# A change to a kernel

A Trainium2 kernel in Tile. Each change is traced through the code before it is run; then its result is given, and at the end why.

## The inputs

The reference program's inputs, by name, type and shape:

~~~text
x: float32 [8, 256, 32, 32]
L0_conv_ln_w: float32 [4, 256]
L0_conv_ln_b: float32 [4, 256]
L0_conv_in_proj_w: float32 [4, 1024, 256]
L0_conv_conv_w: float32 [4, 512, 4]
L0_conv_conv_b: float32 [4, 512]
L0_conv_x_proj_w: float32 [4, 48, 512]
L0_conv_dt_proj_w: float32 [4, 512, 16]
L0_conv_dt_proj_b: float32 [4, 512]
L0_conv_A_log: float32 [4, 512, 16]
L0_conv_D: float32 [4, 512]
L0_conv_out_proj_w: float32 [4, 256, 512]
L0_conv_se_w1: float32 [64, 256]
L0_conv_se_b1: float32 [64]
L0_conv_se_w2: float32 [256, 64]
L0_conv_se_b2: float32 [256]
L0_conv_bn_w: float32 [256]
L0_conv_bn_b: float32 [256]
L1_conv_w_proj: float32 [256, 768]
L1_conv_b_proj: float32 [768]
L1_conv_w_out: float32 [256, 256]
L1_conv_b_out: float32 [256]
L2_conv_Wq: float32 [256, 256]
L2_conv_bq: float32 [256]
L2_conv_Wk: float32 [256, 256]
L2_conv_bk: float32 [256]
L2_conv_Wv: float32 [256, 256]
L2_conv_bv: float32 [256]
L2_conv_gamma: float32 [1]
L3_conv_Wq: float32 [256, 256]
L3_conv_bq: float32 [256]
L3_conv_Wk: float32 [256, 256]
L3_conv_bk: float32 [256]
L3_conv_Wv: float32 [256, 256]
L3_conv_bv: float32 [256]
L3_conv_Wo: float32 [256, 256]
L3_conv_bo: float32 [256]
~~~

## The kernel

This version passes the check below. Parts that the changes do not touch are left out, as marked.

~~~python
import math
from contextlib import ExitStack
from itertools import chain
import numpy as np
import concourse.bass as bass
import concourse.tile as tile
from concourse import mybir
from concourse._compat import with_exitstack
from concourse.masks import make_identity
F32 = mybir.dt.float32
AF = mybir.ActivationFunctionType
ALU = mybir.AluOpType
AX = mybir.AxisListType
PSUM = bass.MemoryType.PSUM
DRAM = bass.MemoryType.DRAM
P = 128
B, C, HW = 8, 256, 1024
CT = C // P
T = 512
NCH = HW // T
NL, DI, DS, DTR, K = 4, 512, 16, 16, 4
DT = DI // P
NG = 2
TT = HW // P
H = P // 2
NB = T // P
NGR = DS // NG
X_B, X_C, XP = 32, 96, 112
V_CW, V_CB, V_DB, V_AL, V_D, V_LW, V_LB, V_N = 0, 16, 20, 24, 88, 92, 94, 96
G_SEB2, G_BNW, G_BNB, G_BQ1, G_BK1, G_BO1, G_BQ2, G_BK2, G_BQ3, G_BK3, G_BO3, G_N = range(0, 24, 2)
class InOrder:
    def __init__(self, tc, engine):
        self.tc, self.engine = tc, engine
    def __getattr__(self, name):
        def call(*args, **kwargs):
            return self.tc.keep_in_program_order(getattr(self.engine, name)(*args, **kwargs))
        return call
class Engines:
    def __init__(self, tc):
        nc = tc.nc
        self.tensor, self.vector, self.scalar, self.gpsimd = (InOrder(tc, e) for e in (nc.tensor, nc.vector, nc.scalar, nc.gpsimd))
        self.sync = nc.sync
LAG_Y = 3
PARTS = ("ct", "a", "bx0", "da0", "y", "z", "bx1", "da1", "b", "hc", "c", "d")
BESIDE_SCAN = (
    ("weights", 2, (0, 2, 2, 7)),
    ("onward", 1, (1, 3, 6, 8, 8, 16, 21, 25, 27, 31, 35, 35, 41, 45, 46, 51)),
    ("turn", 1, (46, 49, 56, 58)),
    ("outward", -1, (6, 13, 16, 20, 23, 30, 32, 33, 37, 41, 48, 50, 53, 53, 61)),
    ("inward", 2, (0, 0, 3, 10, 15, 19, 19, 29, 29, 34, 40, 43, 44, 44, 44, 46, 49, 59, 63)),
)
DIAGONALS = (12, 20, 36, 40, 44, 48, 52, 56)
def mamba_phase(tc, ctx, a, spill, ident, gvec, stats):
    nc = Engines(tc)
    cst = ctx.enter_context(tc.tile_pool(name="m_cst", bufs=1))
    wp = ctx.enter_context(tc.tile_pool(name="m_w", bufs=1))
    wk1 = ctx.enter_context(tc.tile_pool(name="m_wk1", bufs=1))
    wk2 = ctx.enter_context(tc.tile_pool(name="m_wk2", bufs=2))
    wk5 = ctx.enter_context(tc.tile_pool(name="m_wk5", bufs=5))
    wk3 = ctx.enter_context(tc.tile_pool(name="m_wk3", bufs=3))
    dgp = ctx.enter_context(tc.tile_pool(name="m_dg", bufs=NGR + 2))
    dap = ctx.enter_context(tc.tile_pool(name="m_da", bufs=8))
    drp = ctx.enter_context(tc.tile_pool(name="m_dr", bufs=3, space=DRAM))
    dr1 = ctx.enter_context(tc.tile_pool(name="m_dr1", bufs=1, space=DRAM))
    ps_b = ctx.enter_context(tc.tile_pool(name="m_psb", bufs=2, space=PSUM))
    ps_y = ctx.enter_context(tc.tile_pool(name="m_psy", bufs=1, space=PSUM))
    ps_m = ctx.enter_context(tc.tile_pool(name="m_psm", bufs=2, space=PSUM))
    mean_w = cst.tile([P, P], F32, name="mean_w")
    nc.gpsimd.memset(mean_w, 1.0 / C)
    eps = cst.tile([P, 1], F32, name="eps")
    nc.gpsimd.memset(eps, 1e-5)
    twin = cst.tile([P, H], F32, name="twin")
    for r in range(2):
        nc.vector.tensor_copy(twin[r * H:(r + 1) * H, :], ident[r * H:(r + 1) * H, r * H:(r + 1) * H])
    HALF = H * NB * H * NG
    diagonals = [dr1.tile([(NGR + 1) * 2 * HALF], F32, name=f"diagonals{k}") for k in range(2)]
    zero = wk1.tile([P, CT, T], F32, name="zero", tag="res")[:, 0, :]
    nc.gpsimd.memset(zero, 0.0)
    for d in diagonals:
        for g in range(NGR + 1):
            nc.sync.dma_start(d[g * 2 * HALF:(g + 1) * 2 * HALF].rearrange("(p r) -> p r", p=P), zero)
    se1 = cst.tile([P, CT, 64], F32, name="se1")
    nc.sync.dma_start(se1, a["se_w1"])
    se2 = cst.tile([64, C], F32, name="se2")
    nc.sync.dma_start(se2, a["se_w2"])
    seb1 = cst.tile([64, 1], F32, name="seb1")
    nc.sync.dma_start(seb1, a["se_b1"])
    seb2 = cst.tile([P, CT], F32, name="seb2")
    nc.scalar.activation(seb2, gvec[:, G_SEB2:G_SEB2 + CT], AF.Identity, scale=-1.0)
    def weights(s):
        l = s["l"]
        if (s["b"], s["c"]) != (0, 0):
            return
        w = layers[l] = {}
        v = w["vec"] = wp.tile([P, V_N], F32, name=f"vec{l}", tag="vec", bufs=2)
        nc.sync.dma_start(v, a["m_vec"][l])
        w["in"] = wp.tile([P, CT, 2 * DI], F32, name=f"win{l}", tag="win")
        nc.sync.dma_start(w["in"], a["m_in"][l])
        yield
        w["A"] = wp.tile([P, DT * DS], F32, name=f"A{l}", tag="A", bufs=2)
        nc.scalar.activation(w["A"], v[:, V_AL:V_AL + DT * DS], AF.Exp)
        nc.scalar.activation(w["A"], w["A"], AF.Identity, scale=-1.0)
        yield
        w["dd"] = wp.tile([P, DT, H], F32, name=f"dd{l}", tag="dd", bufs=2)
        for j in range(DT):
            nc.gpsimd.tensor_scalar_mul(w["dd"][:, j, :], twin, v[:, V_D + j:V_D + j + 1])
        yield
        ps = ps_m.tile([P, T], F32, name=f"pib{l}", tag="mm")
        for e in range(2 * DT):
            for k in range(CT):
                nc.tensor.matmul(ps[:, e:e + 1], lhsT=w["in"][:, k, e * P:(e + 1) * P], rhs=v[:, V_LB + k:V_LB + k + 1],
                                 start=(k == 0), stop=(k == CT - 1))
        w["ib"] = wp.tile([P, 2 * DT], F32, name=f"ib{l}", tag="ib")
        nc.scalar.copy(w["ib"], ps[:, :2 * DT])
        w["nb"] = wp.tile([P, DT], F32, name=f"nb{l}", tag="nb")
        nc.scalar.activation(w["nb"], w["ib"][:, :DT], AF.Identity, scale=-1.0)
        w["cb"] = wp.tile([P, DT], F32, name=f"cb{l}", tag="cb")
        taps = v[:, V_CW:V_CW + DT * K].rearrange("p (j k) -> p k j", k=K)
        nc.gpsimd.tensor_tensor(w["cb"], taps[:, 0, :], taps[:, 1, :], ALU.add)
        for k in range(2, K):
            nc.gpsimd.tensor_tensor(w["cb"], w["cb"], taps[:, k, :], ALU.add)
        nc.gpsimd.tensor_tensor(w["cb"], w["cb"], w["ib"][:, :DT], ALU.mult)
        nc.gpsimd.tensor_tensor(w["cb"], w["cb"], v[:, V_CB:V_CB + DT], ALU.add)
        yield
        for k in range(CT):
            nc.scalar.activation(w["in"][:, k, :], w["in"][:, k, :], AF.Identity, scale=v[:, V_LW + k:V_LW + k + 1])
    def x_weights(l, w):
        w["x"] = wp.tile([P, DT, XP], F32, name=f"wx{l}", tag="wx")
        nc.sync.dma_start(w["x"], a["m_x"][l])
    def dt_weights(l, w):
        w["dt"] = wp.tile([H + DTR, DI], F32, name=f"wdt{l}", tag="wdt")
        for r in range(2):
            nc.sync.dma_start(w["dt"][r * H:r * H + DTR, :], a["m_dt"][l])
    def out_weights(l, w):
        w["out"] = wp.tile([P, DT, C], F32, name=f"wo{l}", tag="wo")
        nc.sync.dma_start(w["out"], a["m_out"][l])
    def exp_ln_table():
        nc.scalar.preload_act_table_set("natural_log_exp_and_others")
    def tokens(t):
        return t.rearrange("p (b h t) -> p h b t", h=2, b=NB)
    def halves(t):
        return t.rearrange("p (h b t) -> p h b t", h=2, b=NB)
    def inward(s):
        l, u, b, c, st = s["l"], s["name"], s["b"], s["c"], s["st"]
        w = s["w"] = layers[l]
        if "x" not in w:
            x_weights(l, w)
        x = load_x(s, "x")
        yield
        pmu = ps_m.tile([P, T], F32, name=f"pmu{u}", tag="mm")
        for k in range(CT):
            nc.tensor.matmul(pmu, lhsT=mean_w, rhs=x[:, k, :], start=(k == 0), stop=(k == CT - 1))
        xn = wk1.tile([P, CT, T], F32, name=f"xn{u}", tag="xn")
        nc.vector.tensor_tensor(xn, x, pmu.unsqueeze(1).to_broadcast([P, CT, T]), ALU.subtract)
        yield
        sq = wk1.tile([P, CT, T], F32, name=f"sq{u}", tag="sq")
        nc.scalar.activation(sq, xn, AF.Square)
        yield
        pvar = ps_m.tile([P, T], F32, name=f"pvar{u}", tag="mm")
        for k in range(CT):
            nc.tensor.matmul(pvar, lhsT=mean_w, rhs=sq[:, k, :], start=(k == 0), stop=(k == CT - 1))
        nc.scalar.activation(pvar, pvar, AF.Ln, bias=eps)
        nc.scalar.activation(pvar, pvar, AF.Exp, scale=-0.5)
        yield
        nc.vector.tensor_tensor(xn, xn, pvar.unsqueeze(1).to_broadcast([P, CT, T]), ALU.mult)
        yield
        def in_proj(e):
            ps = ps_m.tile([P, T], F32, name=f"pin{u}_{e}", tag="mm")
            for k in range(CT):
                nc.tensor.matmul(ps, lhsT=w["in"][:, k, e * P:(e + 1) * P], rhs=xn[:, k, :],
                                 start=(k == 0), stop=(k == CT - 1))
            return ps
        if c == 0:
            st["tail"] = [wk2.tile([P, DT, K - 1], F32, name=f"tail{u}_{h}", tag=f"tail{h}") for h in range(NCH)]
            nc.gpsimd.tensor_copy(st["tail"][0], w["nb"].unsqueeze(2).to_broadcast([P, DT, K - 1]))
        tail = st["tail"][c]
        head = wk1.tile([P, DT, K - 1], F32, name=f"head{u}", tag="head")
        more = wk1.tile([P, DT, K - 1], F32, name=f"more{u}", tag="more")
        taps = w["vec"][:, V_CW:V_CW + DT * K].rearrange("p (j k) -> p j k", k=K)
        nc.gpsimd.tensor_tensor(head, tail, taps[:, :, 0:1].to_broadcast([P, DT, K - 1]), ALU.mult)
        for k in range(1, K - 1):
            n = K - 1 - k
            nc.gpsimd.tensor_tensor(more[:, :, :n], tail[:, :, k:], taps[:, :, k:k + 1].to_broadcast([P, DT, n]), ALU.mult)
            nc.gpsimd.tensor_tensor(head[:, :, :n], head[:, :, :n], more[:, :, :n], ALU.add)
        xin = s["xin"] = []
        for q in range(DT // 2):
            xin.append(wk5.tile([P, 2, T], F32, name=f"xin{u}_{q}", tag="xin"))
            for i in range(2):
                j = 2 * q + i
                ps = in_proj(j)
                nc.scalar.activation(xin[q][:, i, :], ps, AF.Identity, scale=taps[:, j, K - 1:K], bias=w["cb"][:, j:j + 1])
                if c == 0:
                    nc.scalar.copy(st["tail"][1][:, j, :], ps[:, T - K + 1:])
                yield
                for k in range(K - 1):
                    n = K - 1 - k
                    nc.vector.scalar_tensor_tensor(xin[q][:, i, n:], ps[:, :T - n], taps[:, j, k:k + 1], xin[q][:, i, n:], ALU.mult, ALU.add)
                yield
            nc.gpsimd.tensor_tensor(xin[q][:, :, :K - 1], xin[q][:, :, :K - 1], head[:, 2 * q:2 * q + 2, :], ALU.add)
        sz = s["sz"] = wk3.tile([P, DT, T], F32, name=f"sz{u}", tag="sz")
        for e in range(DT):
            ps = in_proj(DT + e)
            nc.scalar.activation(sz[:, e, :], ps, AF.Identity, bias=w["ib"][:, DT + e:DT + e + 1])
            yield
        for q in range(DT // 2):
            nc.scalar.activation(xin[q], xin[q], AF.Silu)
        nc.scalar.activation(sz, sz, AF.Silu)
        exp_ln_table()
        yield
        pp = ps_m.tile([P, T], F32, name=f"pp{u}", tag="mm")
        for i in range(DT):
            nc.tensor.matmul(pp[:XP, :], lhsT=w["x"][:, i, :], rhs=xin[i // 2][:, i % 2, :], start=(i == 0), stop=(i == DT - 1))
        proj = s["proj"] = wk1.tile([XP, T], F32, name=f"proj{u}", tag="proj")
        nc.scalar.copy(tokens(proj), halves(pp[:XP, :]))
        cd = s["cd"] = drp.tile([DS, T], F32, name=f"cdr{u}", tag="cdr")
        for h in range(2):
            nc.sync.dma_start(halves(cd)[:, h], tokens(proj[X_C:X_C + DS, :])[:, h])
        yield
    def onward(s):
        w, u, xin, proj = s["w"], s["name"], s["xin"], s["proj"]
        if "dt" not in w:
            dt_weights(s["l"], w)
        def col(i):
            return w["vec"][:, i:i + 1]
        pb = ps_m.tile([P, NB, DS], F32, name=f"pb{u}", tag="mm")
        for k in range(NB):
            nc.tensor.transpose(pb[:, k, :], proj[X_B:X_B + DS, k * P:(k + 1) * P], ident[X_B:X_B + DS, X_B:X_B + DS])
        bt = s["bt"] = wk1.tile([P, NB, DS], F32, name=f"bt{u}", tag="bt")
        nc.scalar.copy(bt, pb)
        scatter(s)
        yield
        s["dt"], s["dtx"], s["dtxT"], s["dg"] = [], [], [], []
        for q in range(DT // 2):
            dt = wk3.tile([P, 2, T], F32, name=f"dt{u}_{q}", tag="dt")
            s["dt"].append(dt)
            e = wk1.tile([P, 2, T], F32, name=f"e{u}_{q}", tag="e")
            pds = [ps_m.tile([P, T], F32, name=f"pd{u}_{q}_{r}", tag="mm") for r in range(2)]
            for r in range(2):
                i = 2 * q + r
                nc.tensor.matmul(pds[r], lhsT=w["dt"][r * H:r * H + DTR, i * P:(i + 1) * P], rhs=tokens(proj[r * H:r * H + DTR, :]),
                                 start=True, stop=True)
            for r in range(2):
                nc.scalar.activation(e[:, r, :], pds[r], AF.Abs, bias=col(V_DB + 2 * q + r))
                nc.scalar.activation(dt[:, r, :], pds[r], AF.Relu, bias=col(V_DB + 2 * q + r))
            yield
            nc.scalar.activation(e, e, AF.Exp, scale=-1.0)
            one = wk1.tile([P, 2, T], F32, name=f"one{u}_{q}", tag="one")
            nc.scalar.activation(one, e, AF.Identity, bias=1.0)
            yield
            ln = wk1.tile([P, 2, T], F32, name=f"ln{u}_{q}", tag="sq")
            nc.scalar.activation(ln, one, AF.Ln)
            nc.scalar.activation(one, one, AF.Identity, scale=-1.0, bias=1.0)
            yield
            nc.gpsimd.tensor_tensor(e, e, one, ALU.add)
            yield
            nc.gpsimd.tensor_tensor(e, e, ln, ALU.add)
            yield
            nc.gpsimd.tensor_tensor(dt, dt, e, ALU.add)
            yield
            dtx = wk1.tile([P, 2, T], F32, name=f"dtx{u}_{q}", tag="dtx")
            for i in range(2):
                nc.gpsimd.tensor_tensor(tokens(dtx[:, i, :]), halves(dt[:, i, :]), halves(xin[q][:, i, :]), ALU.mult)
            s["dtx"].append(dtx)
            yield
    def turn(s):
        u = s["name"]
        for q in range(DT // 2):
            dtxT = wk3.tile([P, 2, NB, P], F32, name=f"dtxT{u}_{q}", tag="dtxT")
            s["dtxT"].append(dtxT)
            for i in range(2):
                pt = ps_m.tile([P, NB, P], F32, name=f"pt{u}_{q}_{i}", tag="mm")
                for k in range(NB):
                    nc.tensor.transpose(pt[:, k, :], s["dtx"][q][:, i, k * P:(k + 1) * P], ident)
                nc.scalar.copy(dtxT[:, i, :, :], pt)
                yield
    def scatter(s):
        d = s["dgd"] = diagonals[s["n"] % len(diagonals)]
        for h in range(2):
            for k in range(NB):
                at = h * HALF + k * H * NG
                to = d[at:at + NGR * 2 * HALF].rearrange("(g r) -> g r", g=NGR)[:, :H * (NB * H * NG + NG)]
                to = to.rearrange("g (p r) -> p g r", p=H)[:, :, :NG]
                nc.sync.dma_start(to, s["bt"][h * H:(h + 1) * H, k, :].rearrange("p (g j) -> p g j", j=NG))
    def diagonal(s):
        g = len(s["dg"])
        dg = dgp.tile([P, NB, H, NG], F32, name=f"dg{s['name']}_{g}", tag="dg")
        nc.sync.dma_start(dg, s["dgd"][g * 2 * HALF:(g + 1) * 2 * HALF].rearrange("(p b t j) -> p b t j", p=P, b=NB, t=H))
        s["dg"].append(dg)
    def load_x(s, what):
        x = wk2.tile([P, CT, T], F32, name=f"{what}{s['name']}", tag="x")
        b, c = s["b"], s["c"]
        src = a["x"][b].rearrange("(k p) t -> p k t", p=P)[:, :, c * T:(c + 1) * T] if s["l"] == 0 else spill[b][c]
        nc.sync.dma_start(x, src)
        return x
    def outward(s):
        w, u, b, c, st = s["w"], s["name"], s["b"], s["c"], s["st"]
        x = load_x(s, "xo")
        yield
        for m in range(CT):
            po = ps_m.tile([P, T], F32, name=f"po{u}_{m}", tag="mm")
            for i in range(DT):
                nc.tensor.matmul(po, lhsT=w["out"][:, i, m * P:(m + 1) * P], rhs=s["sz"][:, i, :],
                                 start=(i == 0), stop=(i == DT - 1))
                if i == 1:
                    yield
            nc.vector.tensor_tensor(x[:, m, :], po, x[:, m, :], ALU.add)
            if m < CT - 1:
                yield
        nc.sync.dma_start(spill[b][c], x)
        if s["l"] < NL - 1:
            return
        if c == 0:
            st["sm"] = wk2.tile([P, NCH, CT], F32, name=f"sm{b}", tag="sm")
        nc.vector.tensor_reduce(st["sm"][:, c, :], x, AX.X, ALU.add)
        yield
        if c < NCH - 1:
            return
        p1 = ps_m.tile([P, T], F32, name=f"se1_{b}", tag="mm")
        for k in range(CT * NCH):
            nc.tensor.matmul(p1[:64, 0:1], lhsT=se1[:, k % CT, :], rhs=st["sm"][:, k // CT, k % CT:k % CT + 1],
                             start=(k == 0), stop=(k == CT * NCH - 1))
        g1 = wk2.tile([64, 1], F32, name=f"g1_{b}", tag="g1")
        nc.scalar.activation(g1, p1[:64, 0:1], AF.Relu, scale=1.0 / HW, bias=seb1)
        yield
        p2 = ps_m.tile([P, T], F32, name=f"se2_{b}", tag="mm")
        for m in range(CT):
            nc.tensor.matmul(p2[:, m:m + 1], lhsT=se2[:, m * P:(m + 1) * P], rhs=g1, start=True, stop=True)
        g2 = wk2.tile([P, CT], F32, name=f"g2_{b}", tag="g2")
        for m in range(CT):
            nc.scalar.activation(g2[:, m:m + 1], p2[:, m:m + 1], AF.Exp, scale=-1.0, bias=seb2[:, m:m + 1])
        nc.scalar.activation(g2, g2, AF.Identity, bias=1.0)
        yield
        nc.vector.reciprocal(g2, g2)
        for h in range(NCH):
            y = x if h == c else wk2.tile([P, CT, T], F32, name=f"sx{b}_{h}", tag="x")
            if h != c:
                nc.sync.dma_start(y, spill[b][h])
            r = wk1.tile([P, CT, T], F32, name=f"res{b}_{h}", tag="res")
            nc.sync.dma_start(r, a["x"][b].rearrange("(k p) t -> p k t", p=P)[:, :, h * T:(h + 1) * T])
            yield
            for m in range(CT):
                nc.scalar.activation(y[:, m, :], y[:, m, :], AF.Identity, scale=g2[:, m:m + 1])
            yield
            nc.gpsimd.tensor_tensor(y, y, r, ALU.add)
            yield
            for m in range(CT):
                nc.vector.bn_stats(stats[:, m, (b * NCH + h) * 6:(b * NCH + h + 1) * 6], y[:, m, :])
            nc.sync.dma_start(spill[b][h], y)
            yield
    def forced(s, q, g, i):
        bx = ps_b.tile([P, T, NG], F32, name=f"bx{s['name']}_{q}_{g}_{i}", tag="bx")
        for k in range(NB):
            for h in range(2):
                for r in range(2):
                    t = h * (T // 2) + k * H
                    nc.tensor.matmul(bx[r * H:(r + 1) * H, t:t + H, :], lhsT=s["dtxT"][q][h * H:(h + 1) * H, i, k, r * H:(r + 1) * H],
                                     rhs=s["dg"][g][h * H:(h + 1) * H, k, :, :], start=True, stop=True)
        return bx
    def decays(s, q, g, i):
        das = []
        for j in range(NG):
            da = dap.tile([P, T], F32, name=f"da{s['name']}_{q}_{g}_{i}_{j}", tag="da")
            nn = (2 * q + i) * DS + NG * g + j
            nc.scalar.activation(da, s["dt"][q][:, i, :], AF.Exp, scale=s["w"]["A"][:, nn:nn + 1])
            das.append(da)
        return das
    def summed(s, q, g, j, h):
        if g == 0 and j == 0:
            s["y"] = [ps_y.tile([P, T], F32, name=f"y{s['name']}_{q}_{r}", tag=f"y{r}") for r in range(2)]
            for r in range(2):
                for i in range(2):
                    nc.tensor.matmul(s["y"][r][i * H:(i + 1) * H, :], lhsT=s["w"]["dd"][r * H:(r + 1) * H, 2 * q + i, :],
                                     rhs=s["xin"][q][r * H:(r + 1) * H, i, :], start=True, stop=False)
        for r in range(2):
            for i in range(2):
                nc.tensor.matmul(s["y"][r][i * H:(i + 1) * H, :], lhsT=twin[r * H:(r + 1) * H, :], rhs=h[r * H:(r + 1) * H, i, j, :],
                                 start=False, stop=(g == NGR - 1 and j == NG - 1))
    def gate(s, q):
        for r in range(2):
            z = s["sz"][:, 2 * q + r, :]
            nc.vector.tensor_tensor(z, s["y"][r], z, ALU.mult)
    units = []
    for l in range(NL):
        for b in range(B):
            st = {}
            for c in range(NCH):
                units.append({"l": l, "b": b, "c": c, "st": st, "n": len(units), "name": f"{l}_{b}_{c}", "last": (b, c) == (B - 1, NCH - 1)})
    steps = [(s, q, g) for s in units for q in range(DT // 2) for g in range(NGR)]
    per_unit = len(steps) // len(units)
    das, cts, hs = {}, {}, {}
    def broadcast(i):
        s, q, g = steps[i]
        ct = cts[i] = wk3.tile([P, NG, T], F32, name=f"ct{s['name']}_{q}_{g}", tag="ct")
        nc.sync.dma_start(ct, s["cd"][NG * g:NG * (g + 1), :].partition_broadcast(P))
    def decay(i, k):
        das[i, k] = decays(*steps[i], k)
    def state(i, k, bx):
        s, q, g = steps[i]
        if k == 0:
            hs[i] = wk3.tile([P, 2, NG, T], F32, name=f"h{s['name']}_{q}_{g}", tag="h", bufs=4)
        c, st = s["c"], s["st"]
        if c == 0 and "h" not in st:
            st["h"] = wk2.tile([P, DT // 2, NGR, 2, NG], F32, name=f"hc{s['name']}", tag="hc")
        for j in range(NG):
            init = 0.0 if c == 0 else st["h"][:, q, g, k, j:j + 1]
            nc.vector.tensor_tensor_scan(hs[i][:, k, j, :], das[i, k][j], bx[:, :, j], init, ALU.mult, ALU.add)
    def product(i):
        s, q, g = steps[i]
        h = hs[i]
        if s["c"] < NCH - 1:
            nc.vector.tensor_reduce(s["st"]["h"][:, q, g, :, :], h[:, :, :, T - 1:T], AX.X, ALU.add)
        nc.gpsimd.tensor_tensor(h, h, cts.pop(i).unsqueeze(1).to_broadcast([P, 2, NG, T]), ALU.mult)
    layers = {}
    stages = {"weights": weights, "inward": inward, "onward": onward, "turn": turn, "outward": outward}
    side = {}
    def beside(n, slot):
        for what, d, when in BESIDE_SCAN:
            if not 0 <= n + d < len(units) or slot not in when:
                continue
            s = units[n + d]
            if slot == when[0]:
                side[what] = stages[what](s)
            for _ in range(when.count(slot)):
                next(side[what], None)
            if slot == when[-1]:
                for _ in side.pop(what):
                    pass
                if what == "turn" and "out" not in s["w"]:
                    out_weights(s["l"], s["w"])
        if slot in DIAGONALS and 0 <= n + 1 < len(units):
            diagonal(units[n + 1])
    for i in range(-2 * per_unit, len(steps) + per_unit):
# ... lines 433 to 457 left out
ATT_W = ("wq1", "wk1", "wv1", "wo1", "wq2", "wk2", "wv2", "wq3", "wk3", "wv3", "wo3")
def bn_scale(nc, cst, gvec, stats):
    eps = cst.tile([P, 1], F32, name="eps2")
    nc.gpsimd.memset(eps, 1e-5)
    mv = cst.tile([P, CT, 2], F32, name="mv")
    bsc = cst.tile([P, CT], F32, name="bsc")
    for m in range(CT):
        nc.vector.bn_aggr(mv[:, m, :], stats[:, m, :])
    nc.scalar.activation(bsc, mv[:, :, 1], AF.Ln, bias=eps)
    nc.scalar.activation(bsc, bsc, AF.Exp, scale=-0.5)
    nc.vector.tensor_tensor(bsc, bsc, gvec[:, G_BNW:G_BNW + CT], ALU.mult)
    return mv, bsc
LAG = {1: 1, 2: 1}
PARTS_H = {1: ("fs", "z", "fo", "0", "1", "2"), 2: ("0", "fs", "fo", "z", "1", "2")}
BESIDE_H = {
# ... lines 473 to 477 left out
PIECES = 52
def attention_phase(tc, ctx, a, spill, ident, gvec, stats, out, top):
    nc = Engines(tc)
    cst = ctx.enter_context(tc.tile_pool(name="f_cst", bufs=1))
    xp = ctx.enter_context(tc.tile_pool(name="f_x", bufs=4))
    qp = ctx.enter_context(tc.tile_pool(name="f_q", bufs=3))
    kp = ctx.enter_context(tc.tile_pool(name="f_k", bufs=2))
    pp = ctx.enter_context(tc.tile_pool(name="f_p", bufs=8))
    zp = ctx.enter_context(tc.tile_pool(name="f_z", bufs=3))
    l2 = ctx.enter_context(tc.tile_pool(name="f_l2", bufs=2))
    sp = ctx.enter_context(tc.tile_pool(name="f_s", bufs=2))
    ps_s = ctx.enter_context(tc.tile_pool(name="f_pss", bufs=2, space=PSUM))
    ps_o = ctx.enter_context(tc.tile_pool(name="f_pso", bufs=4, space=PSUM))
    def load(name, shape, src):
        t = cst.tile(shape, F32, name=name)
        nc.sync.dma_start(t, src)
        return t
    xs = {}
    def load_x(b):
        x = xs[b] = xp.tile([P, CT, HW], F32, name=f"fx{b}", tag="x")
        for h in range(NCH):
            nc.sync.dma_start(x[:, :, h * T:(h + 1) * T], spill[b][h])
    load_x(0)
    w = {k: load(k, [P, CT, C], a[k]) for k in ("wq1", "wk1", "wv1")}
    bv = {1: load("bv1", [P, C], a["bv1"].partition_broadcast(P))}
    ones = cst.tile([P, 64], F32, name="ones")
    nc.gpsimd.memset(ones, 1.0)
    ok = cst.tile([P, T], F32, name="ok")
    nc.gpsimd.memset(ok, 1.0)
    mv, bsc = bn_scale(nc, cst, gvec, stats)
    nmu = cst.tile([P, CT], F32, name="nmu")
    nc.scalar.activation(nmu, mv[:, :, 0], AF.Identity, scale=-1.0)
    def gcol(i):
        return gvec[:, i:i + 1]
    def project(name, wt, m, x, half):
        ps = ps_o.tile([P, T], F32, name=name, tag="o")
        for k in range(CT):
            nc.tensor.matmul(ps, lhsT=wt[:, k, m * P:(m + 1) * P], rhs=x[:, k, half * T:(half + 1) * T],
                             start=(k == 0), stop=(k == CT - 1))
        return ps
    def qkv(n, b, x, bq, bk, s):
        u = f"{n}_{b}"
        q = s["q"] = qp.tile([P, CT, HW], F32, name=f"fq{u}", tag="q")
        k = s["k"] = kp.tile([P, CT, HW], F32, name=f"fk{u}", tag="k") if bk is not None else None
        v = s["v"] = qp.tile([P, TT, C], F32, name=f"fv{u}", tag="v")
        for m in range(CT):
            for dst, wn, bias in ((q, "wq", bq), (k, "wk", bk)):
                if dst is None:
                    continue
                for half in range(2):
                    ps = project(f"f{wn}{u}_{m}_{half}", w[f"{wn}{n}"], m, x, half)
                    nc.vector.tensor_scalar(dst[:, m, half * T:(half + 1) * T], ps, bias[:, m:m + 1], None, ALU.add)
                    yield
        for t in range(0, TT, 2):
            ps = ps_o.tile([P, 2, C], F32, name=f"fwv{u}_{t}", tag="o")
            for j in range(2):
                for kc in range(CT):
                    nc.tensor.matmul(ps[:, j, :], lhsT=x[:, kc, (t + j) * P:(t + j + 1) * P], rhs=w[f"wv{n}"][:, kc, :],
                                     start=(kc == 0), stop=(kc == CT - 1))
            nc.vector.tensor_tensor(v[:, t:t + 2, :], ps, bv[n].unsqueeze(1).to_broadcast([P, 2, C]), ALU.add)
            yield
    def heads(n, b, s, D, scale):
# ... lines 540 to 544 left out
        def weights(i):
            m, half, kt = steps[i]
            scs = [ps_s.tile([P, 2, T], F32, name=f"fs{u}_{i}_{j}", tag="s") for j in range(pairs)]
            for h in range(2 * pairs):
                r = h * D
                nc.tensor.matmul(scs[h // 2][:, h % 2, :], lhsT=k[r:r + D, m, kt * P:(kt + 1) * P], rhs=q[r:r + D, m, half * T:(half + 1) * T],
                                 start=True, stop=True)
            ps = probs[i] = []
            for j in range(pairs):
                p = pp.tile([P, 2, T], F32, name=f"fp{u}_{i}_{j}", tag="p")
                nc.scalar.activation(p, scs[j], AF.Exp, scale=scale)
                ps.append(p)
        def product(i):
            m, half, kt = steps[i]
            if kt == 0:
                acc[m, half] = ps_o.tile([P, T], F32, name=f"fo{u}_{m}_{half}", tag="o")
            if kt == 1:
                acc[m, half, "z"] = [zp.tile([P, 2, T], F32, name=f"fz{u}_{m}_{half}_{j}", tag="z") for j in range(pairs)]
# ... lines 563 to 567 left out
            if kt:
                for j in range(pairs):
                    add = nc.gpsimd.tensor_tensor if j else nc.vector.tensor_tensor
                    add(acc[m, half, "z"][j], acc[m, half, "z"][j] if kt > 1 else probs[i - 1][j], ps[j], ALU.add)
                del probs[i - 1]
        def divide(i):
# ... lines 574 to 577 left out
            z = ps_o.tile([P, T], F32, name=f"fzs{u}_{m}_{half}", tag="o")
# ... lines 579 to 581 left out
            rec = sp.tile([P, T], F32, name=f"frec{u}_{m}_{half}", tag="rec")
            nc.vector.reciprocal(rec, z)
            nc.vector.tensor_tensor(q[:, m, half * T:(half + 1) * T], acc.pop((m, half)), rec, ALU.mult)
            for op, bound in ((ALU.is_le, 1e25), (ALU.is_ge, 1e-37)):
                f = sp.tile([P, T], F32, name=f"fok{u}_{m}_{half}_{bound}", tag="f")
                nc.gpsimd.tensor_scalar(f, rec, bound, None, op)
                nc.gpsimd.tensor_tensor(ok, ok, f, ALU.mult)
        lag = LAG[pairs]
        for i in range(len(steps) + lag + 1):
            for part in PARTS_H[pairs]:
                if part == "fs":
                    if i < len(steps):
                        weights(i)
                elif part == "z":
                    if 0 <= i - lag - 1:
# ... lines 597 to 602 left out
    def residual(b, x, s):
        for m in range(CT):
            for half in range(2):
                sl = slice(half * T, (half + 1) * T)
                ps = project(f"fpo1_{b}_{m}_{half}", w["wo1"], m, s["q"], half)
                nc.vector.scalar_tensor_tensor(x[:, m, sl], ps, gcol(G_BO1 + m), x[:, m, sl], ALU.add, ALU.add)
                yield
    def output(b, s):
        for m in range(CT):
            for half in range(2):
                sl = slice(half * T, (half + 1) * T)
                ps = project(f"fpo3_{b}_{m}_{half}", w["wo3"], m, s["q"], half)
                y = sp.tile([P, T], F32, name=f"fy3_{b}_{m}_{half}", tag="y")
                nc.vector.tensor_scalar(y, ps, gcol(G_BO3 + m), None, ALU.add)
                nc.sync.dma_start(out[b, m * P:(m + 1) * P, sl], y)
                yield
    def layer2(b, x):
# ... lines 620 to 623 left out
        def energies(t):
            sc = ws[t] = ps_s.tile([P, 2, T], F32, name=f"fs2{b}_{t}", tag="s")
            for half in range(2):
                for m in range(CT):
                    nc.tensor.matmul(sc[:, half, :], lhsT=q[:, m, t * P:(t + 1) * P], rhs=x[:, m, half * T:(half + 1) * T],
                                     start=(m == 0), stop=(m == CT - 1))
            e = es[t] = l2.tile([P, 1], F32, name=f"fe2{b}_{t}", tag="e")
            nc.vector.tensor_reduce(e, sc, AX.XY, ALU.min)
        def weights(t):
            p = ps[t] = l2.tile([P, HW], F32, name=f"fp2{b}_{t}", tag="p2")
            z = es[t, "z"] = l2.tile([P, 1], F32, name=f"fz2{b}_{t}", tag="z")
            nc.scalar.activation(p, ws.pop(t).rearrange("p h t -> p (h t)"), AF.Exp, bias=es.pop(t), scale=-1.0, accum_out=z)
        def scale(t):
            z = es.pop((t, "z"))
            nc.vector.reciprocal(z, z)
            rz = l2.tile([P, 1], F32, name=f"frz2{b}_{t}", tag="rz")
            nc.scalar.activation(rz, z, AF.Identity, scale=gamma)
            nc.scalar.activation(ps[t], ps[t], AF.Identity, scale=rz)
        def turn(t):
            p = ps.pop(t)
            pt = pts[t] = l2.tile([P, TT, P], F32, name=f"fpt2{b}_{t}", tag="pt")
            for g in range(2):
                tr = ps_o.tile([P, TT // 2, P], F32, name=f"ft2{b}_{t}_{g}", tag="o")
                for j in range(TT // 2):
                    kt = g * TT // 2 + j
                    nc.tensor.transpose(tr[:, j, :], p[:, kt * P:(kt + 1) * P], ident)
                nc.vector.tensor_copy(pt[:, g * TT // 2:(g + 1) * TT // 2, :], tr)
        def product(t):
            pt = pts.pop(t)
            po = ps_o.tile([P, CT, P], F32, name=f"fo2{b}_{t}", tag="o")
            for m in range(CT):
                for kt in range(TT):
                    nc.tensor.matmul(po[:, m, :], lhsT=v[:, kt, m * P:(m + 1) * P], rhs=pt[:, kt, :],
                                     start=(kt == 0), stop=(kt == TT - 1))
            nc.vector.tensor_tensor(q[:, :, t * P:(t + 1) * P], po, x[:, :, t * P:(t + 1) * P], ALU.add)
        for i in range(TT + 2):
            if i < TT:
# ... lines 661 to 664 left out
            if i < TT:
                weights(i)
            yield
            if 0 <= i - 1 < TT:
                turn(i - 1)
            if i < TT:
                scale(i)
            yield
        nc.gpsimd.tensor_tensor(x, s["q"], pe, ALU.add)
        yield
    def begin(b, s):
        if b not in xs:
            load_x(b)
        x = xs[b]
        for m in range(CT):
            nc.scalar.activation(x[:, m, :], x[:, m, :], AF.Identity, bias=nmu[:, m:m + 1])
            nc.scalar.activation(x[:, m, :], x[:, m, :], AF.Identity, scale=bsc[:, m:m + 1], bias=gcol(G_BNB + m))
        yield
        yield from qkv(1, b, x, gvec[:, G_BQ1:G_BQ1 + CT], gvec[:, G_BK1:G_BK1 + CT], s)
# ... lines 684 to 688 left out
    def end(i):
        if i:
            n, b = order[i - 1]
            if n == 1:
                yield from residual(b, xs[b], state[1, b])
                yield from layer2(b, xs[b])
            else:
                yield from output(b, state[3, b])
    def begins(i):
        if i + 1 < len(order):
            n, b = order[i + 1]
            if n == 1:
                yield from begin(b, state[1, b])
            else:
                yield from qkv(3, b, xs[b], gvec[:, G_BQ3:G_BQ3 + CT], gvec[:, G_BK3:G_BK3 + CT], state[3, b])
    for _ in begin(0, state[1, 0]):
# ... lines 705 to 710 left out
    w["wq2"] = cst.tile([P, CT, C], F32, name="wqk2")
    bias2 = cst.tile([P, CT], F32, name="bias2")
    for m in range(CT):
        ps = ps_o.tile([P, T], F32, name=f"wqk2_{m}", tag="o")
# ... lines 715 to 718 left out
        ps = ps_o.tile([P, T], F32, name=f"bias2_{m}", tag="o")
# ... lines 720 to 723 left out
    for i, (n, b) in enumerate(order):
        D = 64 if n == 1 else 32
# ... lines 726 to 729 left out
        for slot in heads(n, b, state[n, b], D, D ** -0.5):
# ... lines 731 to 738 left out
        for _ in both:
            pass
    for _ in output(B - 1, state[3, B - 1]):
        pass
    low = cst.tile([P, 1], F32, name="low")
    nc.vector.tensor_reduce(low, ok, AX.X, ALU.min)
    ps = ps_o.tile([P, T], F32, name="fcount", tag="o")
    nc.tensor.matmul(ps[0:1, 0:1], lhsT=low, rhs=ones[:, 0:1], start=True, stop=True)
    nc.vector.tensor_scalar(top, ps[0:1, 0:1], P - 0.5, None, ALU.is_lt)
def general_attention(tc, ctx, a, spill, ident, gvec, stats, out):
    nc = tc.nc
    xp = ctx.enter_context(tc.tile_pool(name="a_x", bufs=2))
    cst = ctx.enter_context(tc.tile_pool(name="a_cst", bufs=1))
    qp = ctx.enter_context(tc.tile_pool(name="a_q", bufs=1))
    pp = ctx.enter_context(tc.tile_pool(name="a_p", bufs=3))
    tp = ctx.enter_context(tc.tile_pool(name="a_t", bufs=2))
    sp = ctx.enter_context(tc.tile_pool(name="a_s", bufs=2))
    ps_s = ctx.enter_context(tc.tile_pool(name="a_pss", bufs=2, space=PSUM))
    ps_t = ctx.enter_context(tc.tile_pool(name="a_pst", bufs=2, space=PSUM))
    ps_o = ctx.enter_context(tc.tile_pool(name="a_pso", bufs=2, space=PSUM))
    def load(name, shape, src):
        t = cst.tile(shape, F32, name=name)
        nc.sync.dma_start(t, src)
        return t
# ... lines 763 to 766 left out
    ones = cst.tile([P, P], F32, name="g_ones")
    nc.gpsimd.memset(ones, 1.0)
    mv, bsc = bn_scale(nc, cst, gvec, stats)
    def gcol(i):
        return gvec[:, i:i + 1]
    def project(name, wt, m, x, half):
        ps = ps_o.tile([P, T], F32, name=name, tag="o")
        for k in range(CT):
            nc.tensor.matmul(ps, lhsT=wt[:, k, m * P:(m + 1) * P], rhs=x[:, k, half * T:(half + 1) * T],
                             start=(k == 0), stop=(k == CT - 1))
        return ps
    def attention(n, b, x, gq, gk, heads, scale, op, finish):
        u = f"{n}_{b}"
        D = C // heads
        q = qp.tile([P, CT, HW], F32, name=f"q{u}", tag="q")
        k = qp.tile([P, CT, HW], F32, name=f"k{u}", tag="k")
        for m in range(CT):
            for half in range(2):
                sl = slice(half * T, (half + 1) * T)
                ps = project(f"pq{u}_{m}_{half}", w[f"wq{n}"], m, x, half)
                nc.vector.tensor_scalar(q[:, m, sl], ps, gcol(gq + m), scale, ALU.add, ALU.mult)
                ps = project(f"pk{u}_{m}_{half}", w[f"wk{n}"], m, x, half)
                nc.scalar.activation(k[:, m, sl], ps, AF.Identity, bias=gcol(gk + m))
        va = qp.tile([P, TT, heads, 2 * D if 2 * D <= P else D], F32, name=f"va{u}", tag="va")
        if 2 * D <= P:
            nc.gpsimd.memset(va[:, :, :, D:], 1.0)
        for t in range(TT):
            ps = ps_o.tile([P, T], F32, name=f"pv{u}_{t}", tag="o")
# ... lines 795 to 797 left out
            nc.vector.tensor_tensor(va[:, t, :, :D], ps[:, :C].rearrange("p (h d) -> p h d", h=heads),
                                    bv[n].rearrange("p (h d) -> p h d", h=heads), ALU.add)
        def operands(h):
            if D > P:
                return [(q[:, m, :], k[:, m, :]) for m in range(CT)]
            r = h * D % P
            return [(q[r:r + D, h * D // P, :], k[r:r + D, h * D // P, :])]
        def weights(h, t):
            s = ps_s.tile([P, HW], F32, name=f"s{u}_{h}_{t}", tag="s")
            qk = operands(h)
            for half in range(2):
                for j, (qj, kj) in enumerate(qk):
                    nc.tensor.matmul(s[:, half * T:(half + 1) * T], lhsT=qj[:, t * P:(t + 1) * P],
                                     rhs=kj[:, half * T:(half + 1) * T], start=(j == 0), stop=(j == len(qk) - 1))
            e = sp.tile([P, 1], F32, name=f"e{u}_{h}_{t}", tag="e", bufs=4)
            nc.vector.tensor_reduce(e, s, AX.X, op, negate=(op == ALU.max))
            p = pp.tile([P, HW], F32, name=f"p{u}_{h}_{t}", tag="p")
            nc.scalar.activation(p, s, AF.Exp, bias=e, scale=1.0 if op == ALU.max else -1.0)
            return p
        def turn(h, t, p, pt):
            for g in range(2):
                ps = ps_t.tile([P, TT // 2, P], F32, name=f"t{u}_{h}_{t}_{g}", tag="t")
                for j in range(TT // 2):
                    kt = g * TT // 2 + j
                    nc.tensor.transpose(ps[:, j, :], p[:, kt * P:(kt + 1) * P], ident)
                qc = t % (TT // 2) * P
                copy = nc.scalar.copy if g else nc.vector.tensor_copy
                copy(pt[:, g * TT // 2:(g + 1) * TT // 2, qc:qc + P], ps)
        def product(h, half, pt):
            def accumulate(name, rows, lhsT):
                o = ps_o.tile([P, T], F32, name=name, tag="o")
                for kt in range(TT):
                    nc.tensor.matmul(o[:rows, :], lhsT=lhsT(kt), rhs=pt[:, kt, :], start=(kt == 0), stop=(kt == TT - 1))
                return o
# ... lines 832 to 840 left out
        for i in range(len(steps) + 2):
            if i < len(steps):
                ps_[i] = weights(*steps[i])
            if 0 <= i - 1 < len(steps):
                h, t = steps[i - 1]
                half = t // (TT // 2)
                if t % (TT // 2) == 0:
                    pts[h, half] = tp.tile([P, TT, T], F32, name=f"pt{u}_{h}_{half}", tag="pt")
                turn(h, t, ps_.pop(i - 1), pts[h, half])
            if i >= 2:
                h, t = steps[i - 2]
# ... lines 852 to 854 left out
    def normalized(n, b, heads, res):
        D = C // heads
        def finish(h, half, os, sums):
            sl = slice(half * T, (half + 1) * T)
            rec = sp.tile([D, T], F32, name=f"rec{n}_{b}_{h}_{half}", tag="rec")
            nc.vector.reciprocal(rec, sums)
            r = h * D % P
            nc.vector.tensor_tensor(res[r:r + D, h * D // P, sl], os[0], rec, ALU.mult)
        return finish
    def layer1(b, x):
        res = qp.tile([P, CT, HW], F32, name=f"res1_{b}", tag="res")
        attention(1, b, x, G_BQ1, G_BK1, 4, 64 ** -0.5, ALU.max, normalized(1, b, 4, res))
        for m in range(CT):
            for half in range(2):
                sl = slice(half * T, (half + 1) * T)
                ps = project(f"po1_{b}_{m}_{half}", w["wo1"], m, res, half)
                nc.vector.scalar_tensor_tensor(x[:, m, sl], ps, gcol(G_BO1 + m), x[:, m, sl], ALU.add, ALU.add)
    def layer2(b, x):
        def finish(h, half, os, sums):
            sl = slice(half * T, (half + 1) * T)
            rec = sp.tile([P, T], F32, name=f"rec2_{b}_{half}", tag="rec")
            nc.vector.reciprocal(rec, sums)
            for m in range(CT):
                t = sp.tile([P, T], F32, name=f"t2_{b}_{half}_{m}", tag="t")
                nc.vector.tensor_tensor(t, os[m], rec, ALU.mult)
                nc.vector.scalar_tensor_tensor(x[:, m, sl], t, gamma, x[:, m, sl], ALU.mult, ALU.add)
        attention(2, b, x, G_BQ2, G_BK2, 1, 1.0, ALU.min, finish)
    def layer3(b, x):
        nc.gpsimd.tensor_tensor(x, x, pe, ALU.add)
        res = qp.tile([P, CT, HW], F32, name=f"res3_{b}", tag="res")
        attention(3, b, x, G_BQ3, G_BK3, 8, 32 ** -0.5, ALU.max, normalized(3, b, 8, res))
        for m in range(CT):
            for half in range(2):
                sl = slice(half * T, (half + 1) * T)
                ps = project(f"po3_{b}_{m}_{half}", w["wo3"], m, res, half)
                y = sp.tile([P, T], F32, name=f"y3_{b}_{m}_{half}", tag="t")
                nc.scalar.activation(y, ps, AF.Identity, bias=gcol(G_BO3 + m))
                nc.sync.dma_start(out[b, m * P:(m + 1) * P, sl], y)
    for b in range(B):
        x = xp.tile([P, CT, HW], F32, name=f"gx{b}", tag="x")
        for h in range(NCH):
            nc.sync.dma_start(x[:, :, h * T:(h + 1) * T], spill[b][h])
        for m in range(CT):
            nc.vector.tensor_scalar(x[:, m, :], x[:, m, :], mv[:, m, 0:1], bsc[:, m:m + 1], ALU.subtract, ALU.mult)
            nc.vector.tensor_scalar(x[:, m, :], x[:, m, :], gcol(G_BNB + m), None, ALU.add)
        layer1(b, x)
        layer2(b, x)
        layer3(b, x)
@with_exitstack
def tile_kernel(ctx: ExitStack, tc: tile.TileContext, a, out):
    nc = tc.nc
    top = ctx.enter_context(tc.tile_pool(name="top", bufs=1))
    ident = top.tile([P, P], F32, name="ident")
    make_identity(nc, ident)
    gvec = top.tile([P, G_N], F32, name="gvec")
    nc.sync.dma_start(gvec, a["g_vec"])
    stats = top.tile([P, CT, B * NCH * 6], F32, name="stats")
    flag = top.tile([1, 1], mybir.dt.int32, name="flag")
    dr = ctx.enter_context(tc.tile_pool(name="spill", bufs=1, space=DRAM))
    spill = [[dr.tile([P, CT, T], F32, name=f"spill{b}_{c}") for c in range(NCH)] for b in range(B)]
# ... lines 915 to 922 left out
def position_encoding():
    c, h, w = C, 32, 32
    d = c // 2
    div = np.exp(np.arange(0.0, d, 2, dtype=np.float32) * np.float32(-(math.log(10000.0) / d)))
    pw = np.arange(w, dtype=np.float32)[:, None] * div
    ph = np.arange(h, dtype=np.float32)[:, None] * div
    pe = np.zeros((c, h, w), np.float32)
    pe[0:d:2] = np.sin(pw).T[:, None, :]
    pe[1:d:2] = np.cos(pw).T[:, None, :]
    pe[d::2] = np.sin(ph).T[:, :, None]
    pe[d + 1::2] = np.cos(ph).T[:, :, None]
    return pe.reshape(CT, P, HW).transpose(1, 0, 2)
def layout(i):
    i = {k: np.asarray(v) for k, v in i.items()}
    m = {k[8:]: v for k, v in i.items() if k.startswith("L0_conv_")}
    def lhs(w):
        *lead, o, n = w.shape
        w = w.reshape(*lead, o, n // P, P)
        return np.moveaxis(w, (-1, -2, -3), (-3, -2, -1))
    def vec(v):
        return np.moveaxis(v.reshape(*v.shape[:-1], -1, P), -1, -2)
    def tiles(w):
        L, n, k = w.shape
        return w.reshape(L, n // P, P, k).transpose(0, 2, 1, 3).reshape(L, P, -1)
# ... lines 947 to 949 left out
    xw = np.zeros((NL, XP, DI), np.float32)
    for at, n in ((0, 0), (X_B, DTR), (H, 0), (X_C, DTR + DS)):
        xw[:, at:at + 16] = m["x_proj_w"][:, n:n + 16]
    wp1 = i["L1_conv_w_proj"].reshape(C, 4, 3, 64).transpose(2, 0, 1, 3).reshape(3, CT, P, C).transpose(0, 2, 1, 3)
    bp1 = i["L1_conv_b_proj"].reshape(4, 3, 64).transpose(1, 0, 2).reshape(3, C)
    return {
# ... lines 956 to 970 left out
        "wq1": wp1[0],
        "wk1": wp1[1],
        "wv1": wp1[2],
        "bv1": bp1[2].reshape(1, C),
# ... lines 975 to 983 left out
def kernel(**inputs):
    import concourse.bacc as bacc
    from concourse.bass_utils import run_bass_kernel_spmd
    nc = bacc.Bacc("TRN2", target_bir_lowering=False, num_devices=1)
    arrays = {f"in_{k}": np.ascontiguousarray(v) for k, v in layout(inputs).items()}
    a = {k[3:]: nc.dram_tensor(k, v.shape, F32, kind="ExternalInput").ap() for k, v in arrays.items()}
    out = nc.dram_tensor("out", (B, C, HW), F32, kind="ExternalOutput").ap()
    with tile.TileContext(nc) as tc:
        tile_kernel(tc, a, out)
    r = run_bass_kernel_spmd(nc, [arrays], core_ids=[0])
    return r.results[0]["out"].reshape(B, C, 32, 32)
~~~

## The check

Each version is built for the chip and then run in the instruction-level simulator with its race detector on. The run must end, and the outputs must be finite and agree with the reference within bounds. A version can fail by a data race, a semaphore race, a deadlock, NaN or inf, wrong values, a read of memory that it has not written, or a refusal by the build. The simulator fills memory that was never written with NaN and refuses most reads of bytes that still belong to an earlier tile. Tile gives a tile its slot at its first write; tiles of one tag take their slots in the order in which the code first writes them, while other ready work may be reordered; a deadlock over slots is found when the kernel is built. The race detector takes semaphore waits and drains, with what follows from them, as order. Queue order serves between TensorE's matmuls and transposes, except in the row-tile case below; on another engine it does not order a compute instruction's write after an earlier compute instruction's read, whatever the distance. It also counts as data races, when nothing orders them, two engines on one PSUM bank and 32-partition quadrant, reads included; two matmuls from different row tiles of one tiling mode into one bank and quadrant; and two Pool instructions in which different Q7 cores both read or both write the same 16 partitions, the cores being counted from each operand's start partition. A wait on an engine's compute instruction covers its earlier compute instructions. Most reads of SBUF or PSUM bytes last written under another tensor's name are refused, padding included.

## Change 1, to the kernel above

~~~diff
--- before.py
+++ after.py
@@ -233,29 +233,12 @@
         for q in range(DT // 2):
             dt = wk3.tile([P, 2, T], F32, name=f"dt{u}_{q}", tag="dt")
             s["dt"].append(dt)
-            e = wk1.tile([P, 2, T], F32, name=f"e{u}_{q}", tag="e")
-            pds = [ps_m.tile([P, T], F32, name=f"pd{u}_{q}_{r}", tag="mm") for r in range(2)]
             for r in range(2):
                 i = 2 * q + r
-                nc.tensor.matmul(pds[r], lhsT=w["dt"][r * H:r * H + DTR, i * P:(i + 1) * P], rhs=tokens(proj[r * H:r * H + DTR, :]),
+                pd = ps_m.tile([P, T], F32, name=f"pd{u}_{q}_{r}", tag="mm")
+                nc.tensor.matmul(pd, lhsT=w["dt"][r * H:r * H + DTR, i * P:(i + 1) * P], rhs=tokens(proj[r * H:r * H + DTR, :]),
                                  start=True, stop=True)
-            for r in range(2):
-                nc.scalar.activation(e[:, r, :], pds[r], AF.Abs, bias=col(V_DB + 2 * q + r))
-                nc.scalar.activation(dt[:, r, :], pds[r], AF.Relu, bias=col(V_DB + 2 * q + r))
-            yield
-            nc.scalar.activation(e, e, AF.Exp, scale=-1.0)
-            one = wk1.tile([P, 2, T], F32, name=f"one{u}_{q}", tag="one")
-            nc.scalar.activation(one, e, AF.Identity, bias=1.0)
-            yield
-            ln = wk1.tile([P, 2, T], F32, name=f"ln{u}_{q}", tag="sq")
-            nc.scalar.activation(ln, one, AF.Ln)
-            nc.scalar.activation(one, one, AF.Identity, scale=-1.0, bias=1.0)
-            yield
-            nc.gpsimd.tensor_tensor(e, e, one, ALU.add)
-            yield
-            nc.gpsimd.tensor_tensor(e, e, ln, ALU.add)
-            yield
-            nc.gpsimd.tensor_tensor(dt, dt, e, ALU.add)
+                nc.scalar.activation(dt[:, r, :], pd, AF.Softplus, bias=col(V_DB + i))
             yield
             dtx = wk1.tile([P, 2, T], F32, name=f"dtx{u}_{q}", tag="dtx")
             for i in range(2):
~~~

### Trace

1. The diff has one hunk, in `onward`.
   - `e` (tag "e", `wk1`) goes.
   - The paired list `pds` becomes one `pd` per `r`, still tag "mm" in `ps_m` (2 bufs).
   - `Abs`, `Relu`, `Exp`, `Identity`, `Ln`, the tiles `one` and `ln` (tag "sq"), and three Pool adds go.
   - `AF.Softplus` writes `dt[:, r, :]` from `pd` with bias `col(V_DB + i)`.
   - Five `yield`s per `q` go. The one before `dtx` stays, as does the one after it.

2. Operands. `pd` is [128, 512] fp32, 2048 bytes, one PSUM bank. The matmul's `lhsT` and `rhs` both begin at partition `r * H` with 16 rows, as before. ScalarE may read PSUM and write SBUF. The bias index `V_DB + i` with `i = 2 * q + r` equals the old `V_DB + 2 * q + r`. Both halves of `dt` are written before `dtx` reads them, so nothing unwritten is read here.

3. Is the function itself a danger? The Trainium skill says that a load is normally placed before each activation that needs another table set, and that a function missing from the active set gives garbage. The Trainium skill does not say which set holds Softplus, so a refusal or a wrong table stays possible. Removing the "sq" use only relieves that tag, which `inward` also writes.

4. PSUM tag "mm". Previously two matmuls were written, then four ACT reads. Now matmul `pd` r=0, Softplus, matmul r=1, Softplus. Each tile has its reader immediately after it, so two buffers rotate freely. Row tiles 0 and 64 write different `pd` tiles, and two live tiles do not share a bank. That part closes.

5. The yields set the code order, so they must be counted. Old `onward`: one yield after `scatter`, then 7 per `q`, 15 in all. Its `BESIDE_SCAN` entry has 16 slots: 1, 3, 6, 8, 8, 16, 21, 25, 27, 31, 35, 35, 41, 45, 46, 51.
   - Old q=0: `dt` first written at the second call, slot 3; `dtx` at the eighth, slot 25.
   - Old q=1: `dt` first written at the ninth call, slot 27; `dtx` at the fifteenth, slot 46.

   New: one yield after `scatter`, then 2 per `q`, 5 in all.
   - New q=0: `dt` at slot 3; `dtx` at slot 6.
   - New q=1: `dt` at slot 8 (fourth call); `dtx` also at slot 8 (fifth call).

   `next(side[what], None)` tolerates the exhausted generator, and `side.pop` at slot 51 finds it empty. The early end itself is harmless; the earlier first writes remain to be checked.

6. How far is slot 8 in the scan? `per_unit` is 2 × 8 = 16 steps, and slot numbers reach 63. That suggests 64 slots per unit, four per step; the loop that maps them is left out. Slot 8 then falls in step 2 of 16, slot 27 in step 6, slot 46 in step 11.

7. Is there a slot for q=1's `dt` at slot 8? `dt` is in `wk3`, tag "dt", bufs=3. First writes run: unit 0 q0 (slot A), unit 0 q1 (B), unit 1 q0 (C), unit 1 q1 (A again). The last needs unit 0's q0 tile released, after all its accessors. Those include `decays`: `nc.scalar.activation(da, s["dt"][q][:, i, :], AF.Exp, ...)` for q=0, g=0 to 7, on ScalarE.

   During n=0, `onward` runs for unit 1. At slot 8 its q=1 Softplus is emitted while unit 0 is at about step 2. Could decays already be emitted through g=7? The `da` tag has 8 buffers and a step uses 4 (`k` = 0, 1 and NG = 2), so about two steps of decays can be live. Those of g=5 to 7 therefore come after slot 8 in the code. In the old order, slot 27 is step 6, where a lead of about one step has covered g=7.

8. Can ScalarE skip ahead to those later decays? `nc = Engines(tc)` wraps `scalar` in `InOrder`, whose call returns `self.tc.keep_in_program_order(...)`. So the g=5 to 7 decays stand behind the q=1 Softplus on ScalarE. That Softplus waits for slot A, which is released only after those decays. This is a cycle within one engine.

9. Does `dtx` fare better? It is in `wk1`, tag "dtx", bufs=1. The q=1 write waits for all reads of the q=0 tile, which are the transposes in `turn` at slots 46 and 49. Formerly the q=1 multiply came at slot 46, about one step before the last of those reads. Now it comes at slot 8, some ten steps before.

   Pool is in program order too, so every later `product` multiply `nc.gpsimd.tensor_tensor(h, h, ...)` stands behind it. TensorE is also in program order. The `summed` matmuls, which read those `h` tiles (LAG_Y = 3 steps), come ahead of `turn`'s transposes. Pool waits on TensorE, TensorE on Pool: a second cycle. The `h` tag's four buffers stop the scan as well.

10. Does the prologue trip first? At n=-1, `onward` runs for unit 0 with no scan steps yet. Its two `dt` tiles take A and B with no earlier tenant. Its q=1 `dtx` waits on `turn` at 46 and 49. The Pool work of `inward` for unit 1 behind it feeds `pp` only at slot 63, after `turn`. The prologue closes; the first trouble is n=0.

11. Weighing. The slot cycles of steps 8 and 9 are independent of each other and come from code order on in-order queues. They appear when Tile schedules the kernel, ahead of any simulated value. The left-out loop could shift the slot numbers by a step or so, but the margins are several steps for `dt` and about ten for `dtx`. A refusal of Softplus ranks second, being unconfirmed. The forecast is a deadlock over tile slots, found at the build.

Verdict before the run: it deadlocks (chance of passing: 4 in 100).

### Result

The version deadlocked.

~~~text
DeadlockException: Deadlock detected!
Tile win1_16298 (needed by I-16299, InstDMACopy from kernel.py::98) is waiting for a slot of tag 'win' of pool 'm_w' (bufs=1); all of that tag's slots are held by win0_161.
Tile wx1_16300 (needed by I-16301, InstDMACopy from kernel.py::129) is waiting for a slot of tag 'wx' of pool 'm_w' (bufs=1); all of that tag's slots are held by wx0_163.
Tile wdt1_17546 (needed by I-17547, InstDMACopy from kernel.py::133) is waiting for a slot of tag 'wdt' of pool 'm_w' (bufs=1); all of that tag's slots are held by wdt0_301.
Tile wo1_18534 (needed by I-18535, InstDMACopy from kernel.py::136) is waiting for a slot of tag 'wo' of pool 'm_w' (bufs=1); all of that tag's slots are held by wo0_447.
Tile vec2_34472 (needed by I-34473, InstDMACopy from kernel.py::96) is waiting for a slot of tag 'vec' of pool 'm_w' (bufs=2); all of that tag's slots are held by vec0_159, vec1_16296.
Tile res0_1_58191 (needed by I-58192, InstDMACopy from kernel.py::322) is waiting for a slot of tag 'res' of pool 'm_wk1' (bufs=1); all of that tag's slots are held by res0_0_57880.
Tile x0_2_0_2700 (needed by I-2701, InstDMACopy from kernel.py::276) is waiting for a slot of tag 'x' of pool 'm_wk2' (bufs=2); all of that tag's slots are held by x0_1_1_1579, xo0_0_0_1727.
Tile dg0_0_1_2_1077 (needed by I-1078, InstDMACopy from kernel.py::270) is waiting for a slot of tag 'dg' of pool 'm_dg' (bufs=10); all of that tag's slots are held by dg0_0_0_0_346, dg0_0_0_1_364, dg0_0_0_2_379, dg0_0_0_3_384, dg0_0_0_4_403, dg0_0_0_5_416, dg0_0_0_6_428, dg0_0_0_7_439, dg0_0_1_0_678, dg0_0_1_1_824.
Tile dt0_0_1_1_612 (needed by I-615, InstActivation from kernel.py::36) is waiting for a slot of tag 'dt' of pool 'm_wk3' (bufs=3); all of that tag's slots are held by dt0_0_0_0_319, dt0_0_0_1_331, dt0_0_1_0_547.
[cut]
~~~

## Trying a fix

Steps 7 and 8 found this: dt0_0_1_1_612 is the fourth "dt" tile and bufs=3 is filled by dt0_0_0_0_319, dt0_0_0_1_331 and dt0_0_1_0_547. The five yields dropped per q must return, so the write is back at slot 27 and "dtx" at slot 46.

~~~diff
--- before.py
+++ after.py
@@ -240,5 +240,6 @@
                                  start=True, stop=True)
                 nc.scalar.activation(dt[:, r, :], pd, AF.Softplus, bias=col(V_DB + i))
-            yield
+            for _ in range(6):
+                yield
             dtx = wk1.tile([P, 2, T], F32, name=f"dtx{u}_{q}", tag="dtx")
             for i in range(2):
~~~

With six yields before dtx and one after, onward yields 1 + 2 * 7 = 15 times again. The dt and dtx first writes regain slots 3, 25, 27 and 46, so both slot cycles close. No tile is added. What remains is AF.Softplus itself: the build may find no table set holding it, or the simulator may refuse it, a fault that the deadlock would have hidden. That risk is considerable. Chance of passing: 50 in 100.

The patched version passed the check.

The run confirms that `AF.Softplus` builds and stays within the bounds; the patched version was not run on a chip. The patch cures the fault for the check: the first writes of `dt` and `dtx` regain their slots. It gives up the shorter `onward`, as five of its calls per `q` now do nothing. Cutting the "onward" row of `BESIDE_SCAN` to 1, 3, 25, 27, 46 would be another place, untried. The "both slot cycles" of the forecast include that of `dtx`, which no printed message line shows.

## Why change 1 failed

One tag's tiles are first written in code order, as the check states, and Tile frees a slot only after all accessors of the tile in it. A write that waits for a slot must therefore not stand, on an engine kept in program order, ahead of the reads that free it. `InOrder` and `bufs=3` are in the code. Before the change, seven yields per `q` kept these lines at safe slots.

On a chip. The build stops while the instructions are being ordered, so no program exists and nothing reaches a chip.

The trace in hindsight. The forecast of a deadlock was right. Steps 5, 7 and 8 decide it: `dt` for `q=1` at slot 8 with three buffers. Step 10 is false at "feeds `pp` only at slot 63": Silu reads `xin` first, in call 18 at slot 59, still after `turn` ends at 58. Step 7's "therefore come after slot 8" rests on a guess: eight `da` buffers limit live tiles, not code order, and the loop giving the lead is left out. The four slots per step in step 6 also rest on that loop. Step 9's `dtx` cycle is not in the printed part of the message, and no run tested it alone. Step 3's doubt about Softplus is settled for the check: the patched version keeps it and passes.

To carry over. When a change adds or removes yields in a generator driven by a fixed slot table, recount which call reaches each first write of a pooled tile. Then check that the accessors that must finish before a slot of its tag is free are neither queued behind it on an engine kept in program order nor waiting, through other engines, for work that is.
